# A change to a kernel

A Trainium2 kernel in raw Bass. Each change is traced through the code before it is run; then its result is given, and at the end why.

## The inputs

From the reference program:

~~~python
kernel_name = 'mk_adaln_attn_ffn_d2_seqx_r8_e5ac83'
~~~

The reference program's inputs, by name, type and shape:

~~~text
x: float32 [8, 128, 512]
itok_B_1_14: int32 [8]
itok_B_3_7: int32 [8]
itok_B_9_3973: int32 [8]
itok_Bx16_0_63: int32 [8, 16]
itok_B_207_1644: int32 [8]
L0_cond_weight: float32 [16, 512, 512]
L0_attn_Wq: float32 [512, 512]
L0_attn_Wk: float32 [512, 512]
L0_attn_Wv: float32 [512, 512]
L0_attn_Wo: float32 [512, 512]
L0_cond2_A: float32 [8, 512, 16]
L0_cond2_B: float32 [8, 16, 512]
L0_ffn_A_w: float32 [512, 512]
L0_ffn_B_w: float32 [512, 512]
L0_ffn_Wq_w: float32 [16, 512]
L0_ffn_keys: float32 [64, 16]
L1_cond_conv_w: float32 [1, 1, 5]
L1_attn_w_qkv: float32 [512, 6144]
L1_attn_w_o: float32 [4096, 512]
L1_cond2_Wq: float32 [4096, 512]
L1_cond2_Wk: float32 [1024, 512]
L1_cond2_Wv: float32 [1024, 512]
L1_cond2_Wo: float32 [512, 4096]
L1_cond2_q_norm_w: float32 [128]
L1_cond2_k_norm_w: float32 [128]
L1_cond2_k_cache: float32 [64, 32, 8, 128]
L1_cond2_v_cache: float32 [64, 32, 8, 128]
L1_ffn_gamma: float32 [512]
L1_ffn_beta: float32 [512]
L1_ffn_w1: float32 [512, 512]
L1_ffn_b1: float32 [512]
L1_ffn_w3: float32 [512, 512]
L1_ffn_b3: float32 [512]
~~~

## The kernel

This version passes the check below. Parts that the changes do not touch are left out, as marked.

~~~python
from contextlib import ExitStack
import numpy as np
import concourse.bass as bass
from concourse import mybir
ALU = mybir.AluOpType
ACT = mybir.ActivationFunctionType
AX = mybir.AxisListType.X
F32 = mybir.dt.float32
F32R = mybir.dt.float32r
BF16 = mybir.dt.bfloat16
I32 = mybir.dt.int32
P = 128
B = 8
D = 512
KT = D // P
H0, HD0 = 32, 16
QUADS = H0 // 4
# ... lines 18 to 73 left out
    def __init__(self, eng, sem, n=0):
        self.eng, self.sem, self.n = eng, sem, n
# ... lines 76 to 81 left out
    def link(self, ins, after=None):
        n = self.mark(ins)
        self.eng.wait_ge(self.sem, n)
        if after:
            after(self.eng)
def wait(eng, sem, n):
    if not isinstance(n, int) or n > 0:
        eng.wait_ge(sem, n)
def pick(ap, i, n=1):
    return ap[:, bass.ds(i, n), :].rearrange("p a b -> p (a b)")
def heads(ap, n):
    return ap.rearrange("p (h d) -> p h d", h=n)
def build(nc, T):
    ctx = ExitStack()
    with ctx:
        def sb(name, shape, dt=F32):
            return ctx.enter_context(nc.sbuf_tensor(name, shape, dt))
        def sem(name):
            return ctx.enter_context(nc.semaphore(name))
        PS = ctx.enter_context(nc.psum_tensor("PS", [P, 8, 512], F32))
        def bank(k, n=512, a=0):
            return PS[:, k, a:a + n]
# ... lines 104 to 123 left out
        with first:
            def sb1(name, shape, dt=F32):
                return first.enter_context(nc.sbuf_tensor(name, shape, dt))
            arena = sb1("arena", [P, 30560])
        with second:
            def sb2(name, shape, dt=F32):
                return second.enter_context(nc.sbuf_tensor(name, shape, dt))
            sb2("stage_kept", [P, 5120])
            x_hi, x_lo = (sb2(f"xT2_{part}", [P, KT, B, P], F32R) for part in ("hi", "lo"))
            o2 = [sb2(f"oT2_{part}", [P, GH, P], F32R) for part in ("hi", "lo")]
# ... lines 134 to 146 left out
        with third:
            def sb3(name, shape, dt=F32):
                return third.enter_context(nc.sbuf_tensor(name, shape, dt))
# ... lines 150 to 155 left out
        ident = cst["ident"]
        def area(a, n):
            return arena[:, a:a + n]
# ... lines 159 to 170 left out
        raw0 = [area(27136, KT * D), area(24576, KT * D), area(14336, KT * D), fw[:, 3072:5120]]
        raw0 = [r.rearrange("p (t n) -> p t n", t=KT) for r in raw0]
# ... lines 173 to 188 stand in the diff
        parity = area(17976, 2)
        causalb = area(17984, GH * P // 2).bitcast(BF16)
# ... lines 191 to 204 left out
        s_wh0, s_wl0 = sem("weights0_hi"), sem("weights0_lo")
        s_ymm, s_yh, s_yl = sem("y_product"), sem("y_hi"), sem("y_lo")
        s_qkv, s_rot, s_vc = sem("q0_k0_v0_products"), sem("q0_then_k0_rotated"), sem("v0_copied")
# ... lines 208 to 215 stand in the diff
        s_xcT, s_xcTc = sem("x1_transposed"), sem("x1T_copied")
        s_dn, s_dnc, s_z = sem("adapter_down_then_router_scores"), sem("adapter_down_masked"), sem("z_product")
        s_tm, s_ex = sem("top_score"), sem("router_and_last_gate_exp")
        s_zg, s_zgT, s_zgTc = sem("z_gated"), sem("zg_transposed"), sem("zgT_copied")
        s_fo, s_x2 = sem("ffn_product"), sem("x2_added")
        s_ym, s_g8 = sem("token_means"), sem("gate_ready")
# ... lines 222 to 230 stand in the diff
                wait(sp, s_ymm, b - 1)
                sp.dma_start(wc[:, b % 2, :, :].unsqueeze(1),
                             T["wcT"][bass.ds(which, 1), :, :].rearrange("a (t p) n -> p a t n", p=P)
                             ).then_inc(s_wc[b % 2], 16)
                sp.dma_start(xs[:, b % 2, :, :].unsqueeze(1),
# ... lines 236 to 238 left out
            sp.dma_start(ids[:], T["ids1"].unsqueeze(0)).then_inc(s_const, 16)
# ... lines 240 to 257 left out
            sp.wait_ge(s_wl0, 4 * KT)
# ... lines 259 to 262 left out
        def pe_layer0(pe, turn_gated, project_q_head, project_kv1, turn_k1):
# ... lines 264 to 274 left out
            def project(b, w, bk):
                for k in range(KT):
                    if b == 0:
                        pe.wait_ge(s_wl0, KT * w + k + 1)
                    for j, (a, c) in enumerate(SPLIT):
                        mm = pe.matmul(bank(bk), y0[a][:, k, :], w0[c][w][:, k, :],
                                       start=(k == 0 and j == 0), stop=(k == KT - 1 and j == 2))
                mm.then_inc(s_qkv, 1)
            def project_q(b):
                pe.wait_ge(s_yl, b + 1)
                wait(pe, s_x2, b - 2)
# ... lines 286 to 288 left out
            def project_v(b):
                project(b, 2, 2)
# ... lines 291 to 297 stand in the diff
            def turn_k0(b):
                pe.wait_ge(s_rot, 2 * b + 2)
                for t in range(KT):
                    mm = pe.transpose(bank(5, P, t * P), qrot[:, 1, t * P:(t + 1) * P], ident)
                mm.then_inc(s_qT, 1)
            def scores(b, u):
                if u == 0:
                    pe.wait_ge(s_qTc, b + 1)
                    pe.wait_ge(s_kbd, b + 1)
# ... lines 307 to 313 stand in the diff
                        pe.wait_ge(s_vc, b + 2)
                    elif b == B - 1:
# ... lines 316 to 320 left out
                for r in range(4):
                    pe.matmul(bank(r), identb[:], causalb, start=True, stop=True, skip_group_check=True)
                for t in range(2):
                    for r in range(4):
                        mm = pe.matmul(bank(r, 2 * P, t * 2 * P), qT0[32 * r:32 * r + 32, b % 2, 2 * u + t, :],
                                       kbd[32 * r:32 * r + 32, b % 2, 2 * u + t, :, :].rearrange("p e n -> p (e n)"),
                                       start=False, stop=True, skip_group_check=True)
# ... lines 328 to 337 stand in the diff
                elif j == 4:
                    pe.wait_ge(a1_xl, 5)
                wait(pe, s_pTc, n - 1)
# ... lines 341 to 366 stand in the diff
                                       start=(k == 0 and j == 0), stop=(k == KT - 1 and j == 2))
                mm.then_inc(s_out, 1)
            def x_transposes(b):
                pe.wait_ge(s_x1, b + 1)
                for t in range(KT):
                    mm = pe.transpose(bank(0, P, t * P), x_res[:, b, t * P:(t + 1) * P], ident)
                mm.then_inc(s_xcT, 1)
            def conv_and_down(b):
                if b:
                    pe.wait_ge(s_conv, 1)
# ... lines 377 to 391 left out
            def z_product(b, bk=7):
# ... lines 393 to 402 left out
                pe.matmul(bank(bk), down, up, start=True, stop=True).then_inc(s_z, 1)
# ... lines 404 to 408 left out
            def ffn_out(b, bk=7):
# ... lines 410 to 412 left out
                for k in range(KT):
                    mm = pe.matmul(bank(bk), zgT[:, k, :], ffnB[:, k, :], start=(k == 0), stop=(k == KT - 1))
# ... lines 415 to 428 left out
                    mm = pe.matmul(bank(7), loraA[:, k, :], ffnA[:, k, :], start=(k == 0), stop=(k == KT - 1))
                mm.then_inc(s_pre, 1)
# ... lines 431 to 474 stand in the diff
                if after:
                    y_product(b + 2)
                elif more:
                    turn_gated(0)
                else:
# ... lines 480 to 499 stand in the diff
            project_v(0)
            y_product(1)
# ... lines 502 to 504 left out
            pe.wait_ge(s_msk, 2)
            for b in range(B):
# ... lines 507 to 513 stand in the diff
            pe.wait_ge(s_x2, B - 1)
            project_q_head(2)
# ... lines 516 to 527 left out
        def dve_layer0(dve, lo_of_gated, lo_of_weights1, lo_of_out_weights1, lo_of_v1):
            ch = Chain(dve, s_dve0)
            def lo_of_weight0(w, k):
                dve.wait_ge(s_wh0, KT * w + k + 1)
                dve.tensor_tensor(w0[1][w][:, k, :], raw0[w][:, k, :], w0[0][w][:, k, :], ALU.subtract).then_inc(s_wl0, 1)
            def y_lo(b):
                dve.wait_ge(s_yh, b + 1)
                dve.tensor_tensor(y0[1], heads(bank(7), KT), y0[0], ALU.subtract).then_inc(s_yl, 1)
            def rotate(b, w, bk):
                dve.wait_ge(s_qkv, 3 * b + w + 1)
                src, dst = heads(bank(bk), H0), heads(qrot[:, w, :], H0)
                tmp, sin = heads(rtmp, H0), heads(cst["sin0"], H0)
                hh = HD0 // 2
                ch.mark(dve.tensor_tensor(tmp[:, :, 0:hh], src[:, :, hh:], sin[:, :, 0:hh], ALU.mult))
                ch.mark(dve.tensor_tensor(tmp[:, :, hh:], src[:, :, 0:hh], sin[:, :, hh:], ALU.mult))
                ch.link(dve.tensor_tensor(qrot[:, w, :], bank(bk), cst["cos0"], ALU.mult))
# ... lines 544 to 549 left out
            def row_max(b, j):
                dve.wait_ge(s_sc, 2 * b + j // 4 + 1)
# ... lines 552 to 569 stand in the diff
                if b == 0:
                    dve.wait_ge(s_fw, 16 * NLOADF)
                dve.tensor_tensor(x_res[:, b, :], bank(0), x_res[:, b, :], ALU.add).then_inc(s_x1, 1)
            def masked_down(b):
# ... lines 574 to 576 left out
                dve.tensor_scalar(down, bank(0, P), onehot[:, b:b + 1], None, ALU.mult).then_inc(s_dnc, 1)
            def gates(b):
# ... lines 579 to 581 left out
                dve.tensor_scalar(fsm[:, 0:1], top1[:, 0:1], -1.0, None, ALU.mult).then_inc(s_tm, 1)
# ... lines 583 to 587 left out
                ch.link(dve.tensor_tensor_reduce(sc1, ex, esel, 1.0, 0.0, ALU.mult, ALU.add, fsm[:, 1:2]))
                ch.link(dve.reciprocal(fsm[:, 2:3], fsm[:, 1:2]))
                ch.link(dve.tensor_scalar(sc2, sc1, fsm[:, 2:3], 2.0, ALU.mult, ALU.mult))
            def z_gated(b, bk=7):
# ... lines 592 to 594 left out
                dve.tensor_tensor(heads(zg, NEXP), heads(bank(bk), NEXP),
                                  sc2.unsqueeze(2).broadcast_to([P, NEXP, ERANK]), ALU.mult).then_inc(s_zg, 1)
            def add_ffn(b, bk=7):
                dve.wait_ge(s_fo, b + 1)
                dve.tensor_tensor(x_res[:, b, :], bank(bk), x_res[:, b, :], ALU.add).then_inc(s_x2, 1)
                dve.wait_ge(s_x2, b + 1)
                ch.link(dve.scalar_tensor_tensor(out=rtmp, in0=cst["iota"], scalar=small_f[:, B + b:B + b + 1],
                                                 in1=x_res[:, b, :], op0=ALU.is_lt, op1=ALU.mult,
                                                 accum_out=ysum[:, b:b + 1]))
                dve.tensor_tensor(ymean[:, b:b + 1], ysum[:, b:b + 1], leninv[:, b:b + 1], ALU.mult).then_inc(s_ym, 1)
            def gate_input(b):
                return dve.tensor_scalar(egate[:, b:b + 1], bank(0, 1, 2 * P), -1.0, 80.0, ALU.mult, ALU.min)
            def gate_ready(b):
                dve.wait_ge(s_ex, b + 2)
                ch.link(dve.tensor_scalar(gate8[:, b:b + 1], egate[:, b:b + 1], 1.0, None, ALU.add))
                dve.reciprocal(gate8[:, b:b + 1], gate8[:, b:b + 1]).then_inc(s_g8, 1)
            def masks():
                dve.wait_ge(s_const, 16 * 3)
# ... lines 613 to 618 stand in the diff
                ch.mark(dve.tensor_tensor(onehot[:], small_f[:, 0:B], cst["adapter"].broadcast_to([P, B]), ALU.is_equal))
                ch.mark(dve.reciprocal(leninv, small_f[:, B:2 * B]))
                ch.link(dve.tensor_scalar(convm, cst["shift"][:, 0:P], conv_w[:, 0:1], None, ALU.mult))
                for k in range(1, TAPS):
                    op = dve.scalar_tensor_tensor(out=convm, in0=cst["shift"][:, k * P:(k + 1) * P],
                                                  scalar=conv_w[:, k:k + 1], in1=convm, op0=ALU.mult, op1=ALU.add)
                    if k < TAPS - 1:
                        ch.link(op)
# ... lines 627 to 650 stand in the diff
                    lo_of_gated(2)
                if b == 0:
# ... lines 653 to 659 stand in the diff
                    masked_down(b - 1)
# ... lines 661 to 691 stand in the diff
            for k in range(KT):
                lo_of_weight0(1, k)
            masks()
# ... lines 695 to 700 stand in the diff
            for k in range(KT):
# ... lines 702 to 711 stand in the diff
            gates(B - 1)
# ... lines 713 to 723 left out
        def act_layer0(act, gate, hi_of_gated, hi_of_weights1, hi_of_out_weights1, kv_copies1, q_head_copy, kT_copy1):
            def hi_of_weight0(w, k):
                act.wait_ge(s_w0[w], 16)
                act.activation(w0[0][w][:, k, :], raw0[w][:, k, :], ACT.Copy).then_inc(s_wh0, 1)
            def y_hi(b):
                act.wait_ge(s_ymm, b + 1)
                if b:
                    act.wait_ge(s_qkv, 3 * b)
# ... lines 732 to 738 stand in the diff
            def k_masked(b):
                if b == 0:
                    act.wait_ge(s_msk, 2)
                act.wait_ge(s_qT, 2 * b + 2)
# ... lines 743 to 757 stand in the diff
                act.activation(xcT.rearrange("p t n -> p (t n)"), bank(0), ACT.Copy).then_inc(s_xcTc, 1)
# ... lines 759 to 766 left out
            def zgT_copy(b, bk=7):
                act.wait_ge(s_zgT, b + 1)
                act.activation(zgT.rearrange("p t n -> p (t n)"), bank(bk), ACT.Copy).then_inc(s_zgTc, 1)
# ... lines 770 to 773 left out
            def cycle(b):
                more, after = b + 1 < B, b + 2 < B
                if b:
                    oT_hi(b - 1)
                exps(b, 0)
                if not more:
                    hi_of_gated(1)
# ... lines 781 to 793 stand in the diff
                    v_copy(b + 1)
                    qT_copy(b + 1)
                else:
                    hi_of_gated(3)
                    gate(4)
                    hi_of_gated(4)
# ... lines 800 to 803 left out
                if more:
# ... lines 805 to 808 left out
                exps(b, 4)
                exps(b, 5)
                if after:
                    y_hi(b + 2)
                elif more:
# ... lines 814 to 826 stand in the diff
                    hi_of_weight0(w, k)
# ... lines 828 to 831 left out
            for k in range(KT):
# ... lines 833 to 840 stand in the diff
            q_head_copy(2)
# ... lines 842 to 846 left out
            hi_of_gated(6)
# ... lines 848 to 852 left out
            hi_of_gated(7)
# ... lines 854 to 873 left out
        s_alibi = sem("alibi_loaded")
# ... lines 875 to 881 stand in the diff
            sp.dma_start(clen_i[:], T["cache_len"].partition_broadcast(P)).then_inc(s_setup, 16)
            sp.dma_start(normw[:, 0, :], T["qnorm"].partition_broadcast(P)).then_inc(s_setup, 16)
            sp.dma_start(normw[:, 1, :], T["knorm"].partition_broadcast(P)).then_inc(s_setup, 16)
        def dve_positions(dve, ch):
            dve.wait_ge(s_setup, 16 * 7)
            dve.tensor_scalar(row0[:].rearrange("p b c -> p (b c)"), page_i[:], float(PAGE * G), cst["inpage"],
                              ALU.mult, ALU.add).then_inc(s_row0, 1)
# ... lines 889 to 891 left out
        def pool_tables(pool):
# ... lines 893 to 900 left out
            pool.wait_ge(s_wl0, 3 * KT)
# ... lines 902 to 965 left out
        def pool_masks(pool):
            pool.wait_ge(a1_xT, B)
            for b in range(B):
                pool.tensor_scalar(keymask[:, b, 0:CACHED], cst["iota"], clen[:, b:b + 1], -NEG,
                                   ALU.is_ge, ALU.mult).then_inc(a2_mask, 1)
                pool.memset(keymask[:, b, CACHED:NKEY], 0.0).then_inc(a2_mask, 1)
        ALIBI_PART = G * GH // 2
        def sp_attentions(sp):
# ... lines 974 to 980 left out
            for g in range(G):
                wait(sp, a1_wl, QPARTS * g)
                sp.dma_start(stage_qkv.rearrange("p t n -> p (t n)"),
                             T["wqkv1"][g, :, :, :].rearrange("p t n -> p (t n)")).then_inc(a1_w, 16)
                wait(sp, a1_wol, GH * g)
# ... lines 986 to 992 left out
            for g in range(G):
                wait(sp, a2_wl, QPARTS * g)
                sp.dma_start(stage_qkv.rearrange("p t n -> p (t n)"),
                             T["wqkv2"][g, :, :, :].rearrange("p t n -> p (t n)")).then_inc(a2_w, 16)
                wait(sp, a2_wol, GH * g)
# ... lines 998 to 1001 left out
            for w, name in enumerate(("w1", "w3")):
# ... lines 1003 to 1011 left out
        def pe_attentions(pe):
            def turn_gated(b):
                pe.wait_ge(a1_g, b + 1)
                wait(pe, a1_xl, b - 1)
                if b == 0:
                    pe.wait_ge(s_rot, 2 * B - 1)
# ... lines 1018 to 1024 stand in the diff
                    mm = pe.transpose(bank(X_BANK[b], P, t * P), hb[:, b % 2, t * P:(t + 1) * P], ident)
                mm.then_inc(a1_xT, 1)
            def project_q_head(n, ks=range(KT)):
                u, r = unit_of(n)
                g, half = u // 2, u % 2
                if ks[0] == 0:
                    pe.wait_ge(a1_xl, GH * (half + 1))
                    pe.wait_ge(a1_wl, QPARTS * g + r + 1)
                    wait(pe, a1_qc, n)
                for k in ks:
                    for j, (a, c) in enumerate(PARTS):
# ... lines 1036 to 1040 left out
            def project_kv1(n):
# ... lines 1042 to 1044 left out
                wait(pe, a1_vl, n)
# ... lines 1046 to 1050 left out
            def turn_k1(n):
                pe.wait_ge(a1_kvc, 2 * n + 1)
                wait(pe, a1_kTc, n)
                pe.transpose(bank(3, P), kn1[:, n % 2, :], ident).then_inc(a1_kT, 1)
            def scores1(i):
# ... lines 1056 to 1058 left out
                wait(pe, a1_max, i)
# ... lines 1060 to 1062 left out
            def turn_probs1(i):
                pe.wait_ge(a1_n, i + 1)
                wait(pe, a1_pTl, i)
# ... lines 1066 to 1068 left out
            def weigh1(i):
# ... lines 1070 to 1073 left out
                wait(pe, a1_ol, i)
# ... lines 1075 to 1078 left out
            def project_out1(i):
# ... lines 1080 to 1082 left out
                wait(pe, a1_acc, i)
# ... lines 1084 to 1120 left out
            def turn_x(b):
# ... lines 1122 to 1124 left out
                else:
                    wait(pe, a2_ol, b + FROM_X - ITEMS)
# ... lines 1127 to 1130 left out
            def project_q(n, ks=range(KT)):
                g, b = group_of(n)
                if ks[0] == 0:
                    pe.wait_ge(a2_xl, b + 1)
                    wait(pe, a2_rq, n)
                    wait(pe, a2_sqq, n)
# ... lines 1137 to 1143 left out
            def project_kv(n):
# ... lines 1145 to 1149 left out
                wait(pe, a2_max, 4 * n - 2)
# ... lines 1151 to 1162 left out
            def turn_q(n):
# ... lines 1164 to 1166 left out
                wait(pe, a2_max, 4 * n)
# ... lines 1168 to 1170 left out
            def turn_k(n):
                pe.wait_ge(a2_kr, n + 1)
                pe.wait_ge(a2_vol, n + 1)
                pe.transpose(bank(2, P), qk2[:, GH * P:], ident).then_inc(a2_kT, 1)
            def scores(i):
# ... lines 1176 to 1178 left out
                for h in range(GH):
                    if h == 0:
                        wait(pe, a2_acc, i - 1)
# ... lines 1182 to 1198 left out
            def turn_probs(i, c):
# ... lines 1200 to 1202 left out
                wait(pe, a2_pTl, n - 1)
# ... lines 1204 to 1211 left out
            def weigh(i, c):
                n = NC * i + c
                pe.wait_ge(a2_pTl, n + 1)
                if c == 0:
                    wait(pe, a2_ol, i)
# ... lines 1217 to 1226 left out
            def project_out(i):
                pe.wait_ge(a2_ol, i + 1)
                pe.wait_ge(a2_wol, GH * (i // B + 1))
                wait(pe, a2_acc, i)
# ... lines 1231 to 1237 left out
            def step(i):
# ... lines 1239 to 1251 left out
                more = i + 2 < ITEMS
# ... lines 1253 to 1276 left out
        def dve_attentions(dve):
# ... lines 1278 to 1292 left out
            def softmax_max1(i):
# ... lines 1294 to 1299 left out
                dve.tensor_scalar(nm1, m1, -float(HD) ** -0.5, None, ALU.mult).then_inc(a1_max, 1)
            def normalise1(i):
                dve.wait_ge(a1_ex, i + 1)
                ch.link(dve.reciprocal(ri1, rs1))
                dve.tensor_tensor(heads(pr1(i), GH), heads(pr1(i), GH), ri1.unsqueeze(2).broadcast_to([P, GH, P]),
                                  ALU.mult).then_inc(a1_n, 1)
# ... lines 1306 to 1316 left out
            def lo_of_o1(i):
                dve.wait_ge(a1_oh, i + 1)
                dve.tensor_tensor(o2[1][:].rearrange("p h n -> p (h n)"), bank(6),
                                  o2[0][:].rearrange("p h n -> p (h n)"), ALU.subtract).then_inc(a1_ol, 1)
# ... lines 1321 to 1354 left out
            def lo_of_x(b):
                dve.wait_ge(a2_xh, b + 1)
                dve.tensor_tensor(x_lo[:, :, b, :], heads(bank(6), KT), x_hi[:, :, b, :], ALU.subtract).then_inc(a2_xl, 1)
# ... lines 1358 to 1366 left out
            def rotate_q(n):
                g, b = group_of(n)
                dve.wait_ge(a2_sqq, n + 1)
                wait(dve, a2_qT, n)
# ... lines 1371 to 1375 left out
                dve.tensor_tensor(heads(qk2[:, 0:GH * P], GH), src, ropec[:, b:b + 1, 0:P].broadcast_to([P, GH, P]),
                                  ALU.mult).then_inc(a2_rq, 1)
# ... lines 1378 to 1380 left out
            def rotate_k(n):
                g, b = group_of(n)
                dve.wait_ge(a2_voh, n + 1)
                wait(dve, a2_kT, n)
# ... lines 1385 to 1387 left out
                dve.tensor_tensor(k, bank(2, P), ropec[:, b, P:2 * P], ALU.mult).then_inc(a2_rk, 1)
# ... lines 1389 to 1391 left out
            def norm_k(n):
                dve.wait_ge(a2_root, n + 1)
                dve.wait_ge(ch.sem, ch.n)
                dve.tensor_scalar(qk2[:, GH * P:], qk2[:, GH * P:], rs5[:, GH:GH + 1], float(HD) ** 0.5,
                                  ALU.mult, ALU.mult).then_inc(a2_kr, 1)
# ... lines 1397 to 1411 left out
            def row_max(i, h):
                b = i % B
                dve.wait_ge(a2_sc, 4 * i + h + 1)
                dve.tensor_tensor_reduce(
                    pr2[:, h, :].rearrange("p (a n) -> p a n", a=2), PS[:, SCORE_BANK[h]:SCORE_BANK[h] + 2, 0:HALF],
                    keymask[:, b, :].rearrange("p (a n) -> p a n", a=2),
                    rs5[:, h:h + 1], BIG, ALU.add, ALU.min, nm2[:, h:h + 1]).then_inc(a2_max, 1)
            def reciprocals(i, hs):
                dve.wait_ge(a2_ex, 4 * i + hs[-1] + 1)
                dve.reciprocal(ri2[:, hs[0]:hs[-1] + 1], rs2[:, hs[0]:hs[-1] + 1]).then_inc(a2_ri, 1)
            def normalise(i, h):
                dve.wait_ge(a2_ri, 2 * i + 1)
                dve.tensor_scalar(pr2[:, h, :], pr2[:, h, :], ri2[:, h:h + 1], None, ALU.mult).then_inc(a2_nd, 1)
# ... lines 1425 to 1430 left out
            def lo_of_o(i):
                dve.wait_ge(a2_oh, i + 1)
                dve.tensor_tensor(o2[1][:].rearrange("p h n -> p (h n)"), bank(6),
                                  o2[0][:].rearrange("p h n -> p (h n)"), ALU.subtract).then_inc(a2_ol, 1)
# ... lines 1435 to 1441 left out
            def step(i):
                g, b = group_of(i)
                more = i + 1 < ITEMS
# ... lines 1445 to 1498 left out
        def act_attentions(act):
            def gate(b):
                act.wait_ge(s_g8, b + 1)
                wait(act, a1_xT, b - 1)
                act.activation(hb[:, b % 2, :], x_res[:, b, :], ACT.Copy, scale=gate8[:, b:b + 1]).then_inc(a1_g, 1)
            def hi_of_gated(b):
                act.wait_ge(a1_xT, b + 1)
                act.activation(x_hi[:, :, b, :], heads(bank(X_BANK[b]), KT), ACT.Copy).then_inc(a1_xh, 1)
            def hi_of_weights1(g, part):
# ... lines 1508 to 1515 left out
                act.activation(w_qkv[0][:, :, a:b], stage_qkv[:, :, a:b], ACT.Copy).then_inc(a1_wh, 1)
            def hi_of_out_weights1(g, h):
# ... lines 1518 to 1520 left out
                else:
                    act.wait_ge(s_out, B)
                act.activation(w_out[0][:, h, :], stage_out[:, h, :], ACT.Copy).then_inc(a1_woh, 1)
            def q_head_copy(n):
                u, r = unit_of(n)
                act.wait_ge(a1_q, n + 1)
                wait(act, a1_sc, GH * (u - 1))
                act.activation(qT1[u % 2][:, r, :, :].rearrange("p b n -> p (b n)"),
                               bank(HEAD_BANK[n] if n < GH else 1), ACT.Copy).then_inc(a1_qc, 1)
            def kv_copies1(n):
                act.wait_ge(a1_kv, n + 1)
                act.activation(kn1[:, n % 2, :], bank(2, P), ACT.Copy).then_inc(a1_kvc, 1)
                act.activation(vo2[0][:, n % 2, :], bank(2, P, P), ACT.Copy).then_inc(a1_kvc, 1)
            def kT_copy1(n):
                act.wait_ge(a1_kT, n + 1)
                act.activation(kT1[:, n % 2, :], bank(3, P), ACT.Copy).then_inc(a1_kTc, 1)
# ... lines 1537 to 1542 left out
            def hi_of_probs1(i):
                act.wait_ge(a1_pT, i + 1)
                act.activation(prT2[0][:, i % 2, :, :].rearrange("p h n -> p (h n)"), bank(4), ACT.Copy).then_inc(a1_pTh, 1)
            def hi_of_o1(i):
                act.wait_ge(a1_pv, i + 1)
                wait(act, a1_out, i)
                act.activation(o2[0][:].rearrange("p h n -> p (h n)"), bank(6), ACT.Copy).then_inc(a1_oh, 1)
# ... lines 1550 to 1585 left out
            def hi_of_x(b):
                act.wait_ge(a2_xT, b + 1)
                act.activation(x_hi[:, :, b, :], heads(bank(6), KT), ACT.Copy).then_inc(a2_xh, 1)
            def hi_of_weights(g, t):
                act.wait_ge(a2_w, 16 * (g + 1))
                if t < KT:
# ... lines 1592 to 1595 left out
                    act.activation(w_qkv[0][:, t, 0:GH * HD], stage_qkv[:, t, 0:GH * HD], ACT.Copy).then_inc(a2_wh, 1)
                else:
# ... lines 1598 to 1601 left out
                    act.activation(w_qkv[0][:, :, GH * HD:QKV], stage_qkv[:, :, GH * HD:QKV], ACT.Copy).then_inc(a2_wh, 1)
            def hi_of_out_weights(g, h):
# ... lines 1604 to 1608 left out
                act.activation(w_out[0][:, h, :], stage_out[:, h, :], ACT.Copy).then_inc(a2_woh, 1)
            def q_squares(n):
                act.wait_ge(a2_q, n + 1)
                wait(act, a2_root, n)
                for h in range(GH):
                    op = act.activation(square2[:, h * P:(h + 1) * P], bank(7, P, h * P), ACT.Square,
                                        accum_out=ssq[:, h:h + 1])
                op.then_inc(a2_sqq, 1)
            def k_squares(n):
                act.wait_ge(a2_kv, n + 1)
                act.activation(square2[:, GH * P:], bank(2, P), ACT.Square,
                               accum_out=ssq[:, GH:GH + 1]).then_inc(a2_sqk, 1)
            def hi_of_own_v(n):
                act.activation(vo2[0][:, n % 2, :], bank(2, P, P), ACT.Copy).then_inc(a2_voh, 1)
            def hi_of_cached_v(n):
                act.wait_ge(a2_vg, 16 * CHUNKS * (n + 1))
                wait(act, a2_pv, NC * (n - 1) + CHUNKS)
                act.activation(vc2[0][:].rearrange("p c d -> p (c d)"), vcache[:].rearrange("p c d -> p (c d)"),
                               ACT.Copy).then_inc(a2_vch, 1)
            def hi_of_cached_k(n):
                act.wait_ge(a2_kcT, n + 1)
                act.activation(kT2[0][:, 0:CACHED], bank(3), ACT.Copy).then_inc(a2_kch, 1)
            def hi_of_q(n):
                act.wait_ge(a2_qT, n + 1)
                act.activation(qT2[0][:].rearrange("p h n -> p (h n)"), bank(1), ACT.Copy).then_inc(a2_qTh, 1)
            def hi_of_own_k(n):
                act.wait_ge(a2_kT, n + 1)
                act.activation(kT2[0][:, CACHED:NKEY], bank(2, P), ACT.Copy).then_inc(a2_kTh, 1)
            def exp(i, h):
                act.wait_ge(a2_max, 4 * i + h + 1)
                act.activation(pr2[:, h, :], pr2[:, h, :], ACT.Exp, bias=nm2[:, h:h + 1], scale=-1.0,
                               accum_out=rs2[:, h:h + 1]).then_inc(a2_ex, 1)
            def normalise(i, h):
                act.wait_ge(a2_ri, 2 * i + 2)
                act.activation(pr2[:, h, :], pr2[:, h, :], ACT.Copy, scale=ri2[:, h:h + 1]).then_inc(a2_na, 1)
# ... lines 1644 to 1656 left out
            def step(i):
                g, b = group_of(i)
                more, after = i + 1 < ITEMS, i + 2 < ITEMS
# ... lines 1660 to 1809 left out
        def dve_quant(dve):
# ... lines 1811 to 1844 left out
            def normalise(b, par):
                dve.tensor_scalar(hn[:, par, :], pick(acc2, b), mv[:, bass.ds(b, 1), 0], rstd[:, bass.ds(b, 1)],
                                  ALU.subtract, ALU.mult).then_inc(s_nm, 1)
# ... lines 1848 to 1994 left out
~~~

## The check

Each version is built for the chip and then run in the instruction-level simulator with its race detector on. The run must end, and the outputs must be finite and agree with the reference within bounds. A version can fail by a data race, a semaphore race, a deadlock, NaN or inf, wrong values, a read of memory that it has not written, or a refusal by the build. The simulator fills memory that was never written with NaN and refuses most reads of bytes that still belong to an earlier tile. The race detector takes semaphore waits and drains, with what follows from them, as order. Queue order serves between TensorE's matmuls and transposes, except in the row-tile case below; on another engine it does not order a compute instruction's write after an earlier compute instruction's read, whatever the distance. It also counts as data races, when nothing orders them, two engines on one PSUM bank and 32-partition quadrant, reads included; two matmuls from different row tiles of one tiling mode into one bank and quadrant; and two Pool instructions in which different Q7 cores both read or both write the same 16 partitions, the cores being counted from each operand's start partition. A wait on an engine's compute instruction covers its earlier compute instructions. Most reads of SBUF or PSUM bytes last written under another tensor's name are refused, padding included.

## Change 1, to the kernel above

~~~diff
--- before.py
+++ after.py
@@ -173,16 +173,15 @@
         xcT = area(14336, D).rearrange("p (t n) -> p t n", t=KT)
         zg = area(14848, D)
         zgT = area(15360, D).rearrange("p (t n) -> p t n", t=KT)
-        v0 = area(15872, 2 * D).rearrange("p (s n) -> p s n", s=2)
-        o_sb = area(16896, D)
+        v0 = area(15872, 2 * H0 // 2 * 48).rearrange("p (s h n) -> p s h n", s=2, h=H0 // 2)
         qrot = area(18432, 2 * D).rearrange("p (w n) -> p w n", w=2)
         qT0 = area(19456, 2 * D).rearrange("p (s t n) -> p s t n", s=2, t=KT)
         rtmp = area(20480, D)
         kbd = area(24576, 4 * D).rearrange("p (s t e n) -> p s t e n", s=2, t=KT, e=2)
         prob = area(27136, 4 * D).rearrange("p (s n) -> p s n", s=4)
-        probT = area(29184, 2 * D).rearrange("p (s n) -> p s n", s=2)
+        probT = [area(a, D) for a in (29184, 29696, 26624, 24064)]
         rmax, nmax = (area(17408 + 16 * i, 16).rearrange("p (s n) -> p s n", s=4) for i in range(2))
-        rsum, rinv = (area(17440 + H0 * i, H0) for i in range(2))
+        rsum, rinv = (area(17440 + 16 * i, 16).rearrange("p (s n) -> p s n", s=4) for i in range(2))
         down = area(17504, P)
         sc0, sc1, sc2, esel, ex = (area(17632 + NEXP * i, NEXP) for i in range(5))
         top1, top2, fsm = (area(17952 + 8 * i, 8) for i in range(3))
@@ -208,8 +207,8 @@
         s_qT, s_qTc, s_kbd = sem("q0_then_k0_transposed"), sem("q0T_copied"), sem("k0T_masked")
         s_sc, s_max, s_pr = sem("scores0"), sem("max0"), sem("probs0")
         s_pT, s_pTc, s_pv = sem("probs0_transposed"), sem("probs0T_copied"), sem("pv0_product")
-        s_o, s_oT, s_oTh, s_oTl, s_out, s_x1 = (sem("o0_scaled"), sem("o0_transposed"), sem("o0T_hi"), sem("o0T_lo"),
-                                                sem("out0_product"), sem("x1_added"))
+        s_pn, s_oTh, s_oTl, s_out, s_x1 = (sem("probs0_normalised"), sem("o0T_hi"), sem("o0T_lo"), sem("out0_product"),
+                                           sem("x1_added"))
         s_dve0, s_msk = sem("dve_chain"), sem("layer0_masks")
         s_fw, s_conv = sem("x_and_ffn_weights_loaded"), sem("conv_matrix")
         s_pre, s_prec = sem("ffn_folded"), sem("ffn_folded_copied")
@@ -222,9 +221,6 @@
         NLOADF = 9
         SPLIT = (0, 0), (0, 1), (1, 0)
         counted = {"dve": 0, "pool": 0}
-        def heads_of(j):
-            u, r = j // 4, j % 4
-            return [16 * u + 8 * t + 2 * r + e for t in range(2) for e in range(2)]
         def sp_layer0(sp):
             def adapter(b):
                 which = sp.value_load(ids[0:1, b:b + 1], min_val=0, max_val=15)
@@ -291,7 +287,7 @@
             def turn_q0(b):
                 pe.wait_ge(s_rot, 2 * b + 1)
                 if b:
-                    pe.wait_ge(s_pTc, QUADS * (b - 1) + 3)
+                    pe.wait_ge(s_pTc, QUADS * (b - 1) + 4)
                 for t in range(KT):
                     mm = pe.transpose(bank(4, P, t * P), qrot[:, 0, t * P:(t + 1) * P], ident)
                 mm.then_inc(s_qT, 1)
@@ -307,7 +303,7 @@
                     if b == 0:
                         pe.wait_ge(s_vc, 1)
                     else:
-                        pe.wait_ge(s_pr, QUADS * b)
+                        pe.wait_ge(s_pn, QUADS * b)
                 else:
                     if b + 1 < B:
                         pe.wait_ge(s_rot, 2 * b + 4)
@@ -328,10 +324,8 @@
                 mm.then_inc(s_sc, 1)
             def probs_transposes(b, j):
                 n = QUADS * b + j
-                pe.wait_ge(s_pr, n + 1)
-                if j == 1:
-                    wait(pe, s_oTl, b)
-                elif j == 4 and b + 1 < B:
+                pe.wait_ge(s_pn, n + 1)
+                if j == 4 and b + 1 < B:
                     pe.wait_ge(s_qTc, b + 2)
                 elif j == 5 and b + 1 < B:
                     pe.wait_ge(s_kbd, b + 2)
@@ -341,26 +335,25 @@
                 for h in range(4):
                     mm = pe.transpose(bank(4 + j % 2, P, h * P), prob[:, j % 4, h * P:(h + 1) * P], ident)
                 mm.then_inc(s_pT, 1)
-            def weighted(b, j):
-                n = QUADS * b + j
-                pe.wait_ge(s_pTc, n + 1)
-                if j == 0:
+            def weighted(b, u):
+                pe.wait_ge(s_pTc, QUADS * b + 4 * u + 4)
+                if u == 0:
                     pe.wait_ge(s_vc, b + 1)
-                    wait(pe, s_o, b)
-                for i, h in enumerate(heads_of(j)):
-                    mm = pe.matmul(bank(6, HD0, h * HD0), probT[:, n % 2, i * P:(i + 1) * P],
-                                   v0[:, b % 2, h * HD0:(h + 1) * HD0], start=(j == 0 and i == 0), stop=True,
-                                   skip_group_check=True)
+                    wait(pe, s_oTl, b)
+                for t in range(2):
+                    for e in range(2):
+                        for r in range(4):
+                            mm = pe.matmul(PS[32 * r:32 * r + 32, 6, (2 * u + t) * P:(2 * u + t + 1) * P],
+                                           v0[:, b % 2, 4 * (2 * u + t) + r, 16 * e:16 * e + 32],
+                                           probT[r][:, (2 * t + e) * P:(2 * t + e + 1) * P],
+                                           start=(u == 0 and t == 0 and e == 0), stop=True, skip_group_check=True)
                 mm.then_inc(s_pv, 1)
-            def out_transposes(b, bk=5):
-                pe.wait_ge(s_o, b + 1)
-                for t in range(KT):
-                    mm = pe.transpose(bank(bk, P, t * P), o_sb[:, t * P:(t + 1) * P], ident)
-                mm.then_inc(s_oT, 1)
             def out_product(b):
                 pe.wait_ge(s_oTl, b + 1)
                 if b == 0:
                     pe.wait_ge(s_wl0, 4 * KT)
+                if b + 1 < B:
+                    pe.wait_ge(s_pr, QUADS * (b + 1) + 1)
                 for k in range(KT):
                     for j, (a, c) in enumerate(SPLIT):
                         mm = pe.matmul(bank(0), o2[a][:, k, :], w0[c][3][:, k, :],
@@ -431,44 +424,39 @@
             def cycle(b):
                 more, after = b + 1 < B, b + 2 < B
                 scores(b, 0)
-                if b:
-                    out_transposes(b - 1)
                 if more:
                     project_q(b + 1)
                 else:
                     turn_gated(1)
+                if b:
+                    out_product(b - 1)
                 probs_transposes(b, 0)
-                if b:
-                    out_product(b - 1)
                 probs_transposes(b, 1)
-                weighted(b, 0)
                 if more:
                     project_k(b + 1)
                 else:
                     turn_gated(2)
+                probs_transposes(b, 2)
+                probs_transposes(b, 3)
                 if b:
                     x_transposes(b - 1)
                 else:
                     fold_router()
-                probs_transposes(b, 2)
-                weighted(b, 1)
                 if more:
                     project_v(b + 1)
                 else:
                     turn_gated(3)
+                weighted(b, 0)
                 if b:
                     conv_and_down(b - 1)
                 else:
                     fold_route()
-                probs_transposes(b, 3)
-                weighted(b, 2)
                 if more:
                     turn_q0(b + 1)
                 else:
                     turn_gated(4)
                 if b:
                     router_scores(b - 1)
-                weighted(b, 3)
                 if more:
                     turn_k0(b + 1)
                 scores(b, 1)
@@ -480,20 +468,17 @@
                     project_q_head(0)
                 probs_transposes(b, 4)
                 probs_transposes(b, 5)
-                weighted(b, 4)
                 if b:
                     z_product(b - 1)
                 else:
                     fold_up()
                 probs_transposes(b, 6)
-                weighted(b, 5)
                 if b:
                     zg_transposes(b - 1)
                 probs_transposes(b, 7)
-                weighted(b, 6)
                 if b:
                     ffn_out(b - 1)
-                weighted(b, 7)
+                weighted(b, 1)
             y_product(0)
             project_q(0)
             project_k(0)
@@ -507,7 +492,6 @@
                 cycle(b)
             turn_gated(5)
             project_kv1(0)
-            out_transposes(B - 1, 4)
             project_q_head(1)
             turn_k1(0)
             out_product(B - 1)
@@ -552,18 +536,15 @@
                 ch.link(dve.tensor_reduce(rmax[:, j % 4, :], heads(bank(j % 4), 4), AX, ALU.max))
                 dve.tensor_scalar(nmax[:, j % 4, :], rmax[:, j % 4, :], -float(HD0) ** -0.5, None,
                                   ALU.mult).then_inc(s_max, 1)
-            def probT_copy(b, j):
+            def normalise(b, j):
                 n = QUADS * b + j
-                dve.wait_ge(s_pT, n + 1)
-                dve.tensor_copy(probT[:, n % 2, :], bank(4 + j % 2)).then_inc(s_pTc, 1)
-            def o_scale(b):
-                dve.wait_ge(s_pv, QUADS * (b + 1))
-                ch.link(dve.reciprocal(rinv, rsum))
-                dve.tensor_tensor(heads(o_sb, H0), heads(bank(6), H0),
-                                  rinv.unsqueeze(2).broadcast_to([P, H0, HD0]), ALU.mult).then_inc(s_o, 1)
-            def oT_lo(b, bk=5):
+                dve.wait_ge(s_pr, n + 1)
+                ch.link(dve.reciprocal(rinv[:, j % 4, :], rsum[:, j % 4, :]))
+                dve.tensor_tensor(heads(prob[:, j % 4, :], 4), heads(prob[:, j % 4, :], 4),
+                                  rinv[:, j % 4, :].unsqueeze(2).broadcast_to([P, 4, P]), ALU.mult).then_inc(s_pn, 1)
+            def oT_lo(b):
                 dve.wait_ge(s_oTh, b + 1)
-                dve.tensor_tensor(o2[1][:].rearrange("p t n -> p (t n)"), bank(bk),
+                dve.tensor_tensor(o2[1][:].rearrange("p t n -> p (t n)"), bank(6),
                                   o2[0][:].rearrange("p t n -> p (t n)"), ALU.subtract).then_inc(s_oTl, 1)
             def add_out(b):
                 dve.wait_ge(s_out, b + 1)
@@ -613,6 +594,10 @@
                 dve.tensor_copy(heads(causalb, GH), cst["causal"].unsqueeze(1).broadcast_to([P, GH, P])).then_inc(s_msk, 1)
                 dve.tensor_reduce(parity, cst["hmask"].rearrange("p (h e) -> p e h", e=2), AX, ALU.add).then_inc(s_msk, 1)
                 dve.tensor_copy(identb[:], ident).then_inc(s_msk, 1)
+            def value_zeros():
+                dve.wait_ge(s_wl0, 3 * KT)
+                for par in range(2):
+                    dve.memset(v0[:, par, :, 16:32], 0.0).then_inc(s_msk, 1)
             def ffn_constants():
                 dve.wait_ge(s_fw, 16 * NLOADF)
                 ch.link(dve.tensor_copy(small_f[:], small_i[:]))
@@ -627,24 +612,22 @@
                 op.then_inc(s_conv, 1)
             def cycle(b):
                 more, after = b + 1 < B, b + 2 < B
-                if b:
-                    o_scale(b - 1)
                 if b > 1:
                     add_ffn(b - 2)
-                row_max(b, 0)
-                row_max(b, 1)
                 if b:
                     oT_lo(b - 1)
-                row_max(b, 2)
-                row_max(b, 3)
-                probT_copy(b, 0)
+                for j in range(4):
+                    row_max(b, j)
+                normalise(b, 0)
+                normalise(b, 1)
                 if more:
                     rotate_q(b + 1)
                 else:
                     lo_of_gated(1)
-                probT_copy(b, 1)
+                normalise(b, 2)
                 if b:
                     add_out(b - 1)
+                normalise(b, 3)
                 if more:
                     rotate_k(b + 1)
                 else:
@@ -653,7 +636,6 @@
                     ffn_constants()
                     dve.wait_ge(s_pre, 1)
                     dve.tensor_copy(route_o.rearrange("p t n -> p (t n)"), bank(0, KT * NEXP)).then_inc(s_prec, 1)
-                probT_copy(b, 2)
                 if not more:
                     lo_of_gated(3)
                 if b:
@@ -661,31 +643,30 @@
                 else:
                     dve.wait_ge(s_pre, 2)
                     dve.tensor_copy(route, bank(0, NEXP)).then_inc(s_prec, 1)
-                probT_copy(b, 3)
                 if not more:
                     lo_of_gated(4)
                 if b:
                     gates(b - 1)
                 if b > 1:
                     gate_ready(b - 2)
-                for j in range(4, QUADS):
-                    row_max(b, j)
                 if not more:
                     for part in range(QPARTS):
                         lo_of_weights1(0, part)
-                probT_copy(b, 4)
+                for j in range(4, QUADS):
+                    row_max(b, j)
+                normalise(b, 4)
                 if after:
                     y_lo(b + 2)
                 elif more:
                     lo_of_gated(0)
-                probT_copy(b, 5)
+                normalise(b, 5)
+                normalise(b, 6)
                 if b:
                     z_gated(b - 1)
                 else:
                     dve.wait_ge(s_pre, 3)
                     dve.tensor_copy(up, bank(7)).then_inc(s_prec, 1)
-                probT_copy(b, 6)
-                probT_copy(b, 7)
+                normalise(b, 7)
             y_lo(0)
             for k in range(KT):
                 lo_of_weight0(0, k)
@@ -695,6 +676,7 @@
             rotate_q(0)
             for k in range(KT):
                 lo_of_weight0(2, k)
+            value_zeros()
             rotate_k(0)
             dve_positions(dve, ch)
             y_lo(1)
@@ -702,10 +684,9 @@
                 lo_of_weight0(3, k)
             for b in range(B):
                 cycle(b)
-            o_scale(B - 1)
             add_ffn(B - 2)
+            oT_lo(B - 1)
             lo_of_gated(5)
-            oT_lo(B - 1, 4)
             lo_of_v1(0)
             add_out(B - 1)
             masked_down(B - 1)
@@ -732,7 +713,12 @@
                 act.activation(y0[0], heads(bank(7), KT), ACT.Copy).then_inc(s_yh, 1)
             def v_copy(b):
                 act.wait_ge(s_qkv, 3 * b + 3)
-                act.activation(v0[:, b % 2, :], bank(2), ACT.Copy).then_inc(s_vc, 1)
+                if b == 0:
+                    act.wait_ge(s_msk, 5)
+                for e in range(2):
+                    op = act.activation(v0[:, b % 2, :, 32 * e:32 * e + 16],
+                                        bank(2).rearrange("p (h n) -> p h n", h=H0 // 2)[:, :, 16 * e:16 * e + 16], ACT.Copy)
+                op.then_inc(s_vc, 1)
             def qT_copy(b):
                 act.wait_ge(s_qT, 2 * b + 1)
                 act.activation(qT0[:, b % 2, :, :].rearrange("p t n -> p (t n)"), bank(4), ACT.Copy).then_inc(s_qTc, 1)
@@ -743,15 +729,21 @@
                 for e in range(2):
                     op = act.activation(kbd[:, b % 2, :, e, :], heads(bank(5), KT), ACT.Copy, scale=parity[:, e:e + 1])
                 op.then_inc(s_kbd, 1)
-            def oT_hi(b, bk=5):
-                act.wait_ge(s_oT, b + 1)
-                act.activation(o2[0][:].rearrange("p t n -> p (t n)"), bank(bk), ACT.Copy).then_inc(s_oTh, 1)
+            def oT_hi(b):
+                act.wait_ge(s_pv, 2 * b + 2)
+                act.activation(o2[0][:].rearrange("p t n -> p (t n)"), bank(6), ACT.Copy).then_inc(s_oTh, 1)
+            def probT_copy(b, j):
+                n = QUADS * b + j
+                if n == 3:
+                    act.wait_ge(s_conv, 1)
+                act.wait_ge(s_pT, n + 1)
+                act.activation(probT[j % 4], bank(4 + j % 2), ACT.Copy).then_inc(s_pTc, 1)
             def exps(b, j):
                 act.wait_ge(s_max, QUADS * b + j + 1)
-                for i, h in enumerate(heads_of(j)):
+                for i in range(4):
                     op = act.activation(prob[:, j % 4, i * P:(i + 1) * P], bank(j % 4, P, i * P), ACT.Exp,
                                         bias=nmax[:, j % 4, i:i + 1], scale=float(HD0) ** -0.5,
-                                        accum_out=rsum[:, h:h + 1])
+                                        accum_out=rsum[:, j % 4, i:i + 1])
                 op.then_inc(s_pr, 1)
             def xT_copy(b):
                 act.wait_ge(s_xcT, b + 1)
@@ -781,13 +773,16 @@
                     gate(2)
                 exps(b, 1)
                 exps(b, 2)
+                probT_copy(b, 0)
+                exps(b, 3)
                 if not more:
                     gate(3)
-                exps(b, 3)
+                    hi_of_gated(2)
+                probT_copy(b, 1)
+                probT_copy(b, 2)
+                probT_copy(b, 3)
                 if b == 2:
                     sines()
-                if not more:
-                    hi_of_gated(2)
                 if b:
                     xT_copy(b - 1)
                 if more:
@@ -814,13 +809,17 @@
                     gate(0)
                     hi_of_gated(0)
                     gate(1)
+                probT_copy(b, 4)
                 exps(b, 6)
                 if not more:
                     q_head_copy(0)
                     gate(5)
+                probT_copy(b, 5)
                 exps(b, 7)
+                probT_copy(b, 6)
                 if b:
                     zgT_copy(b - 1)
+                probT_copy(b, 7)
             y_hi(0)
             for w in range(3):
                 for k in range(KT):
@@ -833,8 +832,8 @@
                 hi_of_weight0(3, k)
             for b in range(B):
                 cycle(b)
+            oT_hi(B - 1)
             hi_of_gated(5)
-            oT_hi(B - 1, 4)
             kv_copies1(0)
             q_head_copy(1)
             kT_copy1(0)
@@ -875,7 +874,7 @@
         s_chp = sem("pool_chain")
         s_trig, s_ang = sem("sine_cosine"), sem("angles")
         angle = area(21504, 2 * D).rearrange("p (w n) -> p w n", w=2)
-        aturn, angle0, part_a = area(20992, D), area(26624, D), area(14848, D)
+        aturn, angle0, part_a = area(20992, D), area(15360, D), area(14848, D)
         def sp_paged_inputs(sp):
             for q in range(4):
                 sp.dma_start(page_i[q * 32:(q + 1) * 32, :], T["pages"][q, :].partition_broadcast(32)).then_inc(s_setup, 16)
@@ -1018,7 +1017,7 @@
                 elif b == 1:
                     pe.wait_ge(s_x2, B - 2)
                 elif b == 6:
-                    pe.wait_ge(s_o, B)
+                    pe.wait_ge(s_oTl, B)
                 elif b == 7:
                     pe.wait_ge(a1_qc, 3)
                 for t in range(KT):
~~~

### Trace

1. Inventory, in diff order.
- Areas: `v0` becomes 15872..17408 as [2,16,48]; `o_sb` goes; `probT` becomes four areas at 29184, 29696, 26624, 24064; `rsum`/`rinv` become [4,4].
- Semaphores: `s_o`, `s_oT` go; `s_pn` arrives. `heads_of` goes.
- `turn_q0` waits for `s_pTc` +4; `scores` waits for `s_pn`.
- `probs_transposes` waits for `s_pn` and drops its `s_oTl` wait.
- `weighted(b,u)` writes transposed output in bank 6; `out_transposes` goes; `out_product` gains an `s_pr` wait.
- PE cycle is reordered, and its tail loses `out_transposes`.
- DVE: `normalise`, `oT_lo` from bank 6, `value_zeros`, new order with `lo_of_weights1` before `row_max` 4..7.
- ACT: split `v_copy`, `oT_hi` from bank 6, `probT_copy`, `exps` into `rsum[:, j % 4, i]`, new order.
- `angle0` moves to 15360; `turn_gated(6)` waits for `s_oTl`.

2. Space. `v0` takes 2*16*48 = 1536 floats, 15872 to 17408, where `rmax` starts. `rsum` is 17440..17456, `rinv` 17456..17472, `down` 17504. `probT[2]` ends at 27136 where `prob` starts; `probT[3]` ends at 24576 where `kbd` starts. No visible overlap between simultaneously live areas.

3. Is the head map right? `scores` puts pair r in bank r, column block 2t+e, so with j=4u+r the head is 16u+8t+2r+e. `weighted` takes pair 4(2u+t)+r, which holds heads 8(2u+t)+2r+e: the same. For u=1,t=0,r=3,e=1 both give 23. `v_copy` puts even values at 0:16 and odd at 32:48, with zeros at 16:32. The slice 0:32 is [even,0] and 16:48 is [0,odd]. Output partition 32r+16e+d in column block 2u+t is feature 128(2u+t)+32r+16e+d, the layout that the old transpose produced. The values agree.

4. Accumulation flags. Each r has its own quadrant of bank 6. The first matmul there (u=0,t=0,e=0) starts, which by the Trainium skill's PSUM page clears the bits over the bank in that quadrant. e=1 adds on set columns; t=1 and u=1 find clear bits and overwrite, then add. K is 128, so no two row tiles occur; M=32 at partitions 0/32/64/96 is a legal column tile. Moving N=128 and fp32 operands are as legal as before.

5. Are the zeros written in time? `value_zeros` waits for `s_wl0` 12, past all readers of `raw0[2]` (14336..16384). `s_msk` counts 3 from `masks` plus 2, so `act.wait_ge(s_msk, 5)` needs both memsets. PE reaches `v0` through `s_vc`. The zero columns are never overwritten. DVE reaches the memsets after `lo_of_weight0(2,k)`, which needs only earlier ACT work, so no cycle forms.

6. Bank 6 and `o2`. For b=1: `weighted(0,1)` makes `s_pv` 2; `oT_hi(0)` waits for 2; `oT_lo(0)` waits for `s_oTh` 1; `weighted(1,0)` waits for `s_oTl` 1. ACT, DVE and PE take turns. Overwriting `o2[0]` in `oT_hi(1)` waits for `s_pv` 4, which PE gives after `out_product(0)` and after having waited for `oT_lo(0)`. Last: `turn_gated(6)` waits for `s_oTl` B.

7. Slots of `prob`, `rsum`, `nmax`. `exps(b,4)` waits for `s_max` from `row_max(b,4)`, which waits for `scores(b,1)`, behind `probs_transposes(b,0..3)` on PE. The same DVE instruction is behind `normalise(b,0)`, so its read of `rsum[0]` is over. At the cycle boundary `scores(b+1,0)` waits for `s_pn` 8(b+1). `rinv` rewritten by `normalise(b,4)`: the links of `normalise(b,1)` onward waited on later DVE instructions, covering the earlier read. The in-place multiply has its reciprocal linked.

8. `probT` and banks 4/5. `probT_copy(b,4)` waits for `s_pT` 8b+5, which lies behind `weighted(b,0)`; `probT_copy(b+1,0)` lies behind `weighted(b,1)`. `weighted(b,0)` waits for 8b+4 copies, `weighted(b,1)` for 8b+8. `wait(pe, s_pTc, n - 1)` frees the same-parity bank. `turn_q0` and `turn_k0` follow the wait for 8b+4. The dropped `s_oTl` wait at j=1 guarded bank 5 against the old output transpose; `s_kbd` b+1 now covers the last reader there.

9. Bank 0. `out_product(b-1)` in cycle b comes before `probs_transposes(b,0)`; its new wait is `s_pr` 8b+1, so `exps(b,0)` has read bank 0, and the max was earlier. For B-1 the condition is off, but `probs_transposes(B-1,4)` already waited for its normalisation. `add_out` then gives `s_x1` before `x_transposes`.

10. `s_pTc` now comes from ACT. Which DVE reads did it cover? In cycle 0 the old `weighted(0,3)` wait covered `dve.tensor_copy(route, bank(0, NEXP))` before `scores(0,1)` wrote bank 0. The printed waits there, `s_rot` 4 and `s_vc`, do not cover it, but lines 316 to 320 of `scores` are left out. No finding can rest on them. The `up` read of bank 7 is covered by `s_pn` 8 in `scores(1,0)`.

11. Middle-cycle deadlock check. PE: scores, q, out, T0, T1, k, T2, T3, x, v, W0. ACT: oT_hi, e0, e1, e2, c0, e3, c1, c2, c3. DVE: add_ffn (for b > 1), oT_lo, four maxima, n0, n1, rotate_q, n2, add_out, n3, rotate_k. c0 needs T0, needing n0 and `oT_lo`: available. T2 needs n2 and c0; n3 needs e3, after c0; T3 needs c1. x needs `add_out`, before n3. No cycle. Second half: T4 n4, T5 n5 and c3, c4 after e5, e6, c5, e7, c6: T6 needs n6 and c4; n7 needs e7; `z_gated` needs only z after T5. It drains.

12. Cycle 0: `probT_copy(0,3)` waits for `s_conv` 1. DVE gives it after n3 and `rotate_k(1)`, whose product precedes T2 on PE. `fold_router` precedes `weighted(0,0)`, so `s_pre` 1 arrives. No cycle.

13. Last cycle: `hi_of_gated(2)` precedes c1; `turn_gated(2)` follows T1 and needs gate(2), issued before e1. `turn_gated(3)` needs gate(3), after e3, and `lo_of_gated(1)`. c3 precedes W0, then `turn_gated(4)`. `lo_of_weights1` before `row_max(b,4)` would hang if ACT made the weight highs after `exps(b,4)`; no printed line after it in the cycle does so, and the likely site, 805 to 808, is left out.

14. Tail: `oT_hi(B-1)` needs `weighted(7,1)`, done; `oT_lo` follows before `lo_of_gated(5)`, and `out_product` comes later. No inversion.

15. `angle0` at 15360 lies under `raw0[2]` and later `zgT`. Pool has `pool.wait_ge(s_wl0, 3 * KT)`; its readers are left out. `zgT` is written only behind `z_gated(0)`, which writes `part_a`'s area first. Nothing printed shows a clash.

16. Weighing: arithmetic, flags, slots and printed waits all close. The riskiest new access is the column-tiled accumulation in bank 6 with four long-lived `probT` slots, closed by `pe.wait_ge(s_pTc, QUADS * b + 4 * u + 4)` and `wait(pe, s_oTl, b)`. Residual risk sits in hidden waits on bank 0 and in aliases of 24064 and 15360. The forecast is a pass.

Verdict before the run: it passes the check (chance of passing: 77 in 100).

### Result

The version passed the check.

## Why change 1 passed

A near version failed with a data race:

~~~text
PsumBankConflict: PSUM bank conflict (core 0): DVE READ(PS) and the earlier PE WRITE(PS) both use PSUM bank 0, partitions 0-31, and nothing orders them: the earlier instruction is PE instruction #266 and engine DVE is only synchronized with PE instructions through #248.
Prior Instruction I-624 :  PE Matmult out=[dt.float32@PS_set:[[4096, 128], [1, 512]]] in=[dt.float32r@w_out_hi_set+512:[[2048, 128], [1, 512]], dt.float32r@oT2_lo_set+128:[[512, 128], [1, 128]]] start_tensor_calc=False stop_tensor_calc=False tile_size=(128, 128) tile_position=(0, 0) 
[cut]
~~~

From that version to this one:

~~~diff
--- before.py
+++ after.py
@@ -353,4 +353,6 @@
                 if b == 0:
                     pe.wait_ge(s_wl0, 4 * KT)
+                if b + 1 < B:
+                    pe.wait_ge(s_pr, QUADS * (b + 1) + 1)
                 for k in range(KT):
                     for j, (a, c) in enumerate(SPLIT):
~~~

The easiest break is PSUM bank 0. `scores(b, 0)` fills it, DVE reads it in `row_max(b, 0)`, ACT reads it in `exps(b, 0)`, and `out_product(b - 1)` then overwrites it. Before the change, `probs_transposes(b, 0)` came first, and its `pe.wait_ge(s_pr, n + 1)` ordered both reads before the product. The change moves the product ahead of that call. `pe.wait_ge(s_pr, QUADS * (b + 1) + 1)` now does the work: called with b = 0, it waits for 9, which is `exps(1, 0)`. That exp waits for `s_max` 9, which follows the maximum's read.

The near version lacks only this wait. Its message names a matmul into bank 0 with `oT2_lo` at +128 and `w_out_hi` at +512. That is `out_product` at k = 1 with the pair (1, 0). DVE was synchronized with PE only through #248, and the write was #266. The DVE read is likely `row_max`'s, since the message does not name its instruction. The rule is the checker's and the PSUM page's: two engines on one bank and quadrant need an order.

In the last call the guard is off, but `probs_transposes(B - 1, 4)` has already waited for the normalised probabilities, which follow the exps that read bank 0.

On a chip. No chip run of this version is shown, and a pass in the simulator leaves that open.

The trace in hindsight. Step 9 decided it: it found the new wait and both bank 0 readers, and the near run confirms the hazard.

Step 8 is false in "`s_kbd` b+1 now covers the last reader there". From b = 1 on, the last reader of bank 5 before `probs_transposes(b, 1)` is `probT_copy(b-1, 7)`. It is covered by the wait for `s_pTc` 8b in `weighted(b-1, 1)`. The `s_kbd` claim holds only for b = 0.

Steps 10, 13 and 15 met left-out lines: the order of the `route` read, where the weight highs are made, and the readers of `angle0`. The pass settles these for the checker. Step 16 called bank 6 the riskiest access, while the near run shows bank 0.

To carry over. When a matmul group is moved ahead of a call whose wait also protected its PSUM bank, list every engine that still reads that bank and find the semaphore that now covers each read. Check the last call separately where the new wait is conditional.
